# Two transformer layers: context attention, gated feed-forward with routing, causal self-attention

A Trainium2 kernel in raw Bass, and a series of changes to it. Each change is traced through the code, then its result is given.

The kernel processes 4 sequences of 512 rows as 16 row tiles of 128, and every engine runs its own instruction stream, with named semaphores as the only order between engines. Float32 operands are split into a rounded high part, copied by the scalar engine, and a remainder, subtracted by the vector engine, so that the tensor engine can form a product in three passes. In the phase between the feed-forward layers and the self-attention, a loop over `b` from -1 to `B - 1` finishes the residual rows of sequence `b + 1` while it builds the rotated queries of sequence `b`. A query row goes from `u` through `qa` and `qb` into a PSUM bank, then into `th` and `tl`, and by DMA to `q_dram`. `end_phase` drains all five engines and makes them wait for each other between phases.

## The inputs

The reference program's inputs, by name, type and shape:

~~~text
x: float32 [4, 512, 512]
ctx_512: float32 [4, 512, 128]
L0_xattn_W_k: float32 [128, 128]
L0_xattn_b_k: float32 [128]
L0_xattn_ln_gamma: float32 [512]
L0_xattn_ln_beta: float32 [512]
L0_ffn_rn_pre1: float32 [512]
L0_ffn_rn_pre2: float32 [512]
L0_ffn_rn_post1: float32 [512]
L0_ffn_rn_post2: float32 [512]
L0_ffn_rn_post: float32 [512]
L0_ffn_w_gate: float32 [512, 2048]
L0_ffn_w_up: float32 [512, 2048]
L0_ffn_w_down: float32 [2048, 512]
L0_ffn_router_w: float32 [512, 8]
L0_ffn_router_scale: float32 [512]
L0_ffn_per_expert_scale: float32 [8]
L0_ffn_we_gate: float32 [8, 512, 256]
L0_ffn_we_up: float32 [8, 512, 256]
L0_ffn_we_down: float32 [8, 256, 512]
L1_xattn_q_norm_w: float32 [512]
L1_xattn_k_norm_w: float32 [128]
L1_xattn_w_out: float32 [512, 512]
L1_ffn_w_gate: float32 [2048, 512]
L1_ffn_w_up: float32 [2048, 512]
L1_ffn_w_down: float32 [512, 2048]
~~~

## The kernel

This version passes the check below. Parts that the changes do not touch are left out, as marked.

~~~python
from contextlib import ExitStack
import concourse.bass as bass
from concourse import mybir
ALU = mybir.AluOpType
ACT = mybir.ActivationFunctionType
AX = mybir.AxisListType
F32 = mybir.dt.float32
F32R = mybir.dt.float32r
BF16 = mybir.dt.bfloat16
P = 128
CREDIT = 2
LEAD = 4
def two_layers(nc, x_in, ctx_in, ctxT_in, wkT_in, bk_in, gamma_in, beta_in, ffn_w_in, rn_pre_in, rn_post_in,
              router_in, router_scale_in, expert_scale_in, q_w_in, k_w_in, woT_in, cos_in, sin_in, out):
    B, S, D = x_in.shape
    C = ctx_in.shape[2]
    NT = B * S // P
    TB = S // P
    KD = D // P
    NH = 16
    NG = 4
    HG = NH // NG
    HD = D // NH
    E = router_in.shape[1]
    HT = ffn_w_in.shape[0] // 3
    STEPS = HT * B
    SIM_SCALE = float(D) ** -0.5
    HEAD_SCALE = float(HD) ** -0.5
    ST = 3 * HD
    ctx = ExitStack()
    with ctx:
        def sem(name):
            return ctx.enter_context(nc.semaphore(name))
        def sb(name, shape, dt=F32, scope=None):
            return (scope or ctx).enter_context(nc.sbuf_tensor(name, shape, dt))
        ps = ctx.enter_context(nc.psum_tensor("ps", [P, 8, 512], F32))
# ... lines 37 to 79 left out
        KT = sb("KT", [ST, B * NG, S], F32R)
# ... lines 81 to 131 left out
        QT = sb("QT", [ST, TB, HG, NG, P], F32R, b_scope)
        V = sb("V", [P, NT, C], F32, b_scope)
# ... lines 134 to 147 left out
        PT = sb("PT", [P, 4, HG * P], F32, b_scope)
# ... lines 149 to 158 left out
        x_dram = nc.dram_tensor("x_dram", (P, NT, D), F32, kind="Internal").ap()
        ka_dram = nc.dram_tensor("ka_dram", (P, NT, C), F32, kind="Internal").ap()
        w_dram = nc.dram_tensor("w_dram", (2, P, TB, D), F32, kind="Internal").ap()
        q_dram = nc.dram_tensor("q_dram", (2, NT, P, D), F32R, kind="Internal").ap()
        k_dram = nc.dram_tensor("k_dram", (2, B, P, S), F32R, kind="Internal").ap()
        aff_dram = nc.dram_tensor("aff_dram", (E, NT * P), F32, kind="Internal").ap()
        def sems(*names):
            return [sem(n) for n in names]
# ... lines 167 to 208 left out
        ENGINES = 5
        LN_EPS, RMS0_EPS, RMS1_EPS = 1e-5, 1e-6, 1e-5
        NU, LAG = TB * NG, 3
        def unit(n):
            return n % NU // NG, n % NG, n // NU
# ... lines 214 to 234 left out
        WAITING = [(LAG - 2, 0), (LAG - 1, 0)]
        FIRST = units_order(range(LAG), [], False)
        BODY = units_order(range(LAG, NU + LAG), WAITING, False)
        LAST = units_order(range(LAG, NU), WAITING, True)
        KEYS = [(n, kt) for n in range(NU + LAG) for kt in range(unit(n)[0] + 1)]
        PER_SEQ = TB * (TB + 1) // 2 * NG
        ACT_KEYS = [k for k in KEYS if k[1] % 2 == 0]
        DVE_KEYS = [k for k in KEYS if k[1] % 2 == 1]
        ACT_PER_SEQ, DVE_PER_SEQ = (sum(k[0] < NU for k in keys) for keys in (ACT_KEYS, DVE_KEYS))
        def bank_of(steps, i):
            before = 0 if steps is FIRST else LAG
            return 4 + (before + sum(s_[0] in ("turn", "project") for s_ in steps[:i])) % 2
        def count(b, per_seq, k):
            return b * per_seq + (k + LEAD)
        def end_of_unit(n, kt):
            return kt == unit(n)[0]
        NORMS = [(0, 0), (0, 1), (0, 2), (1, 0), (0, 3), (1, 1), (1, 2), (1, 3)]
        def row_no(k, b, i):
            return NORMS.index((k, b)) * TB + i
        def G_KINDS(b):
            return slice(0 if b + 1 < B else 1, 2 if b >= 0 else 1)
        def KINDS(b):
            return slice(0 if b + 1 < B else min(b - B + 2, 2), min(b + 2, 3))
        def end_phase(eng, n):
            eng.drain().then_inc(phase_done, 1)
            eng.wait_ge(phase_done, ENGINES * n)
        def step_no(part, i, j):
            return i * (2 * B) + (part * STEPS + j)
# ... lines 263 to 272 left out
        def _(sp):
# ... lines 274 to 296 left out
            def stream(part, i):
                for q in range(2):
                    sp.wait_ge(w_low, i * 6 + 3 * (part * HT + q + 1))
                    load(raw[:, q, :, :], ffn_w_in[bass.ds(i * 2 + (part * HT + q + 2), 1)].rearrange("o p m n -> p (o m) n")).then_inc(w_loaded[q], 16)
# ... lines 301 to 323 left out
            def residual_rows(t):
                if t < NT:
                    sp.wait_ge(g_added, t - TB + 1)
                    load(xr[:, t % TB, :], x_dram[:, t, :]).then_inc(xr_loaded[t % TB], 16)
            for b in range(B):
                sp.wait_ge(k_high, b + 1)
                load(k_dram[0, b].bitcast(F32), th[:, b % 2, :].bitcast(F32)).then_inc(k_stored, 16)
                sp.wait_ge(k_low, b + 1)
                load(k_dram[1, b].bitcast(F32), tl[:, b % 2, :].bitcast(F32)).then_inc(k_stored, 16)
                sp.wait_ge(k_stored, 32 * (b + 1))
                sp.sem_inc(k_spun, 1)
            for t in range(TB, 2 * TB):
                residual_rows(t)
            for t in range(NT):
                residual_rows(t + 2 * TB)
                sp.wait_ge(q_high, t + 1)
                load(q_dram[0, t].bitcast(F32), th[:, t % 2, :].bitcast(F32)).then_inc(q_high_stored[t % 2], 16)
                sp.wait_ge(q_low, t + 1)
                load(q_dram[1, t].bitcast(F32), tl[:, t % 2, :].bitcast(F32)).then_inc(q_low_stored[t % 2], 16)
            for q in range(2):
                sp.wait_ge(q_high_stored[q], 16 * (NT // 2))
# ... lines 345 to 357 left out
        def _(pool):
            chained = [0]
            def link(ins):
                chained[0] += 1
                ins.then_inc(pool_chain, 1)
                pool.wait_ge(pool_chain, chained[0])
# ... lines 364 to 377 left out
            nc.gpsimd.iota(desc[:, :], pattern=[[-1, E]], base=E, channel_multiplier=0,
                           allow_small_or_imprecise_dtypes=True).then_inc(consts_ready, 1)
            nc.gpsimd.memset(accD[:, :, :], 0.0).then_inc(acc_zero, 1)
            pool.wait_ge(x_spilled, 16)
# ... lines 382 to 384 left out
            def heads(a):
                return a.rearrange("p (h c) -> p h c", c=HD)
            def halves_swapped(out_, in_, table):
                mul(out=heads(out_)[:, :, 0:H2], in0=heads(in_)[:, :, H2:HD], in1=heads(table)[:, :, 0:H2], op=ALU.mult)
                return mul(out=heads(out_)[:, :, H2:HD], in0=heads(in_)[:, :, 0:H2], in1=heads(table)[:, :, H2:HD], op=ALU.mult)
            def times_table(out_, w_, table, t):
                n = out_.shape[-1] // HD
                return mul(out=heads(out_), in0=heads(w_), in1=table[:, t:t + 1, :].broadcast_to((P, n, HD)), op=ALU.mult)
# ... lines 393 to 430 left out
            def sum_parts(t):
                pool.wait_ge(g_parts, t + 1)
                mul(out=accD[:, t, :], in0=ta[:, t % TB, :], in1=tb[:, t % TB, :], op=ALU.add).then_inc(g_sum, 1)
            def query_sine(t):
                pool.wait_ge(u_ready, t + 1)
                if t >= 2:
                    pool.wait_ge(q_turned, t - 1)
                halves_swapped(qb[:, t % 2, :], u[:, t % TB, :], wsin[:, t % TB, :]).then_inc(qb_ready, 1)
            def load_queries(t, q_tile):
                for r, part in enumerate((0, 1, 0)):
                    fetch(QT[r * HD:(r + 1) * HD, t, :, :, :].rearrange("c h g n -> c h (g n)"),
                          q_tile(part).rearrange("(h c) m -> c h m", c=HD)).then_inc(qt_loaded[t], 16)
            def first_queries(t):
                pool.wait_ge(q_high_stored[t % 2], 16 * (t // 2 + 1))
                pool.wait_ge(q_low_stored[t % 2], 16 * (t // 2 + 1))
                load_queries(t, lambda part: q_dram[part, t])
# ... lines 447 to 449 left out
            for b in range(-1, B):
                for i in range(TB):
# ... lines 452 to 455 left out
                    if b == B - 1 and i == 0:
                        pool.wait_ge(g_added, NT)
                        pool.wait_ge(k_spun, B)
                        for r, part in enumerate((0, 0, 1)):
# ... lines 460 to 470 left out
        def _(pe):
            mm, turn = nc.tensor.matmul, nc.tensor.transpose
            def three(out_ap, ah, al, bh, bl, start, stop):
                mm(out_ap, ah, bh, start=start, stop=False)
                mm(out_ap, ah, bl, start=False, stop=False)
                return mm(out_ap, al, bh, start=False, stop=stop)
# ... lines 477 to 496 left out
            def down(part, i, j):
# ... lines 498 to 503 left out
                for t in range(TB):
                    tsl = slice(t * P, (t + 1) * P)
                    last = three(ps[:, 4 + t, :], hidh[:, q, tsl], hidl[:, q, tsl], wh[:, w, 2, :], wl[:, w, 2, :], True, True)
                last.then_inc(out_done, 1)
            def ffn(part, chain_start, chain_end):
                if chain_start and part:
                    gate_up(part, 0, 0)
                with pe.Fori(0, HT // 2 - 1) as i:
# ... lines 512 to 522 left out
            def project_context(b):
                pe.wait_ge(ctx_low, b + 1)
                three(ps[:, 2, :], wkh[:, :], wkl[:, :], cTh[:, :], cTl[:, :], True, True).then_inc(kv_done, 1)
                pe.wait_ge(kv_biased, b + 1)
                if b:
                    pe.wait_ge(kv_low, b)
                for j in range(TB):
                    last = turn(ps[:, 3, j * P:(j + 1) * P], kvf[:, j * P:(j + 1) * P], ident[:, :])
                last.then_inc(kv_turned, 1)
            def turn_rows(k, b):
                for i in range(TB):
                    m = row_no(k, b, i)
                    pe.wait_ge(xn_ready, m + 1)
                    if m >= 2:
                        pe.wait_ge(xt_low, m - 1)
                    for d in range(KD):
                        last = turn(ps[:, m % 2, d * P:(d + 1) * P], xn[:, m % 2, d * P:(d + 1) * P], ident[:, :])
                    last.then_inc(xt_turned, 1)
            def similarities(b):
# ... lines 542 to 548 left out
                for i in range(TB):
                    if b:
                        pe.wait_ge(a_scaled, TB * (b - 1) + i + 1)
                    isl = slice(i * P, (i + 1) * P)
                    three(ps[:, 4 + i, :], oTh[:, isl], oTl[:, isl], kvTh[:, b, :], kvTl[:, b, :], True, True).then_inc(sim_done, 1)
            project_context(0)
            turn_rows(0, 0)
# ... lines 556 to 565 left out
            def logits(b):
                bs = slice(b * S, (b + 1) * S)
                pe.wait_ge(xt_low, row_no(1, b, TB - 1) + 1)
                for d in range(KD):
                    last = three(ps[0:E, 4 + b, :], rwh[:, d, :], rwl[:, d, :], xTh[:, d, bs], xTl[:, d, bs], d == 0, d == KD - 1)
                last.then_inc(lg_done, 1)
# ... lines 572 to 575 left out
            for t in range(NT):
                last = turn(ps[:, 3, t * E:(t + 1) * E], lgT[:, t // TB, t % TB * P:(t % TB + 1) * P], ident[0:E, 0:E])
            last.then_inc(lg_turned, 1)
            gate_up(0, 0, 0)
            pe.wait_ge(aff_ready, 1)
            for t in range(NT):
                last = turn(ps[0:E, 4 + t // TB, t % TB * P:(t % TB + 1) * P], lg[:, t, :], ident[:, :])
            last.then_inc(aff_turned, 1)
            pe.wait_ge(aff_copied, 1)
            ffn(0, True, False)
            ffn(1, False, True)
            end_phase(pe, 2)
            pe.wait_ge(v_loaded, 32)
            for b in range(B):
                if b >= 2:
                    pe.wait_ge(k_low, b - 1)
                for t in range(TB):
                    last = turn(ps[:, b % 2, t * P:(t + 1) * P], ka[:, b * TB + t, :], ident[:, :])
                last.then_inc(k_turned, 1)
            pe.wait_ge(k_low, B)
            for t in range(NT):
                pe.wait_ge(qa_ready, t + 1)
                pe.wait_ge(qb_ready, t + 1)
                if t >= 2:
                    pe.wait_ge(q_low, t - 1)
                for d in range(KD):
                    dsl = slice(d * P, (d + 1) * P)
                    mm(ps[:, t % 2, dsl], qa[:, t % 2, dsl], ident[:, :], start=True, stop=False)
                    last = mm(ps[:, t % 2, dsl], qb[:, t % 2, dsl], ident[:, :], start=False, stop=True)
                last.then_inc(q_turned, 1)
            end_phase(pe, 3)
            def scores(b, n, hp):
                qt, g, db = unit(n)
                L = max(256, (qt + 1) * P)
                pe.wait_ge(exp_done, b * (2 * NU) + (2 * (n - 1) + hp + 1 + LEAD))
                if g == 0 and hp == 0:
                    pe.wait_ge(qt_loaded[qt], b * 48 + 48 * (db + 1))
                for h in (2 * hp, 2 * hp + 1):
                    mm(ps[:, h, 0:L], QT[:, qt, h, g, :],
                       KT[:, bass.ds(b * NG + (db * NG + g), 1), 0:L].rearrange("p o n -> p (o n)"), start=True, stop=True)
                    last = mm(ps[:, h, qt * P:(qt + 1) * P], identb[:, :], maskb[:, :], start=False, stop=True, skip_group_check=True)
                last.then_inc(s_done, 1)
            def bank_free(b, steps, i):
                users = [s_ for s_ in steps[:i] if s_[0] in ("turn", "project")]
                if len(users) >= 2:
                    kind, n, kt = users[-2]
                    if kind == "project":
                        pe.wait_ge(proj_added, count(b, TB, n + 1))
                    else:
                        wait_copied(b, n, kt)
# ... lines 626 to 628 left out
            def wait_copied(b, n, kt):
                if kt % 2:
                    pe.wait_ge(p_copied_dve, count(b, DVE_PER_SEQ, DVE_KEYS.index((n, kt)) + 1))
                else:
                    pe.wait_ge(p_copied_act, count(b, ACT_PER_SEQ, ACT_KEYS.index((n, kt)) + 1))
            def turn_p(b, n, kt, bank):
                if kt == 0:
                    pe.wait_ge(exp_done, count(b, 2 * NU, 2 * n + 2))
                for h in range(HG):
                    last = turn(ps[:, bank, h * P:(h + 1) * P], Pr[:, n % 2, h, kt * P:(kt + 1) * P], ident[:, :])
                last.then_inc(p_turned, 1)
            def values(b, n, kt):
# ... lines 641 to 646 left out
                for h in range(HG):
                    last = mm(ps[h * HD:(h + 1) * HD, 6 + n % 2, 0:P], Vb[:, kt, g * HD:(g + 1) * HD],
                              PT[:, KEYS.index((n, kt)) % 4, h * P:(h + 1) * P], start=(kt == 0), stop=end_of_unit(n, kt))
                last.then_inc(pv_done, 1)
                if end_of_unit(n, kt):
                    pe.wait_ge(rinv_ready, count(b, NU, n + 1))
                    turn(ps[:, 6 + n % 2, P:2 * P], rE[:, n % 4, :, :].rearrange("p h c -> p (h c)"), ident[:, :]).then_inc(o_done, 1)
            def project(b, qt, bank):
                pe.wait_ge(attn_low, count(b, TB, qt + 1))
                for g in range(NG):
                    last = three(ps[:, bank, :], aTh[:, qt % 2, g, :], aTl[:, qt % 2, g, :], woh[:, g, :], wol[:, g, :], g == 0, g == NG - 1)
                last.then_inc(proj_done, 1)
# ... lines 659 to 679 left out
            pe.wait_ge(xt_low, 3 * NT)
            ffn(2, True, True)
        @block.scalar
        def _(act):
            func = nc.scalar.activation
            chained, roots = [0], [0]
            def link(ins):
                chained[0] += 1
                ins.then_inc(act_chain, 1)
                act.wait_ge(act_chain, chained[0])
            def root():
                roots[0] += 1
                act.wait_ge(root_asked, roots[0])
                func(sd[:, :], vv[:, :], ACT.Sqrt).then_inc(root_done, 1)
            def prep(k):
                root()
                for t in range(NT):
                    act.wait_ge(xt_turned, NT * k + t + 1)
                    func(xTh[:, :, t * P:(t + 1) * P], ps[:, t % 2, :].rearrange("p (k n) -> p k n", k=KD), ACT.Copy).then_inc(xt_high, 1)
            def split_high(part, T, w, m):
                if m == 0:
# ... lines 701 to 708 left out
            def step(part, i, j, chain_end):
# ... lines 710 to 720 left out
                act.wait_ge(out_done, s + (CREDIT - 1))
                func(hidh[:, q, :], hid[:, q, :], ACT.Copy).then_inc(hid_high, 1)
            def ffn(part, chain_start, chain_end):
                if chain_start and part:
# ... lines 725 to 740 left out
            def squares(k, a, t):
                link(func(xn[:, k, :], a[:, t, :], ACT.Square, accum_out=ssq[:, k, t:t + 1]))
            def expert_squares(b):
                act.wait_ge(acc_added, 2 * STEPS - B + b + 1 + CREDIT)
                for t in range(b * TB, (b + 1) * TB):
                    squares(1, accM, t)
# ... lines 747 to 754 left out
            def a_root(kinds):
                roots[0] += 1
                act.wait_ge(root_asked, roots[0])
                func(a_sd[:, kinds, :], a_vv[:, kinds, :], ACT.Sqrt).then_inc(root_done, 1)
                act.wait_ge(rows_ready, roots[0])
            def g_root(b):
                kinds = G_KINDS(b)
                roots[0] += 1
                act.wait_ge(root_asked, roots[0])
                func(a_sd[:, kinds, :], a_vv[:, kinds, :], ACT.Sqrt).then_inc(root_done, 1)
                g_turns[0] += 1
                act.wait_ge(g_scaled, g_turns[0])
            g_turns = [0]
            def project_context(b):
                act.wait_ge(ctxT_loaded, 16 * (b + 1))
                if b:
                    act.wait_ge(kv_done, b)
                func(cTh[:, :], cT32[:, :], ACT.Copy).then_inc(ctx_high, 1)
                act.wait_ge(kv_done, b + 1)
                if b:
# ... lines 775 to 777 left out
                act.wait_ge(kv_biased, b + 1)
                func(kvTh[:, b, :], kvf[:, :], ACT.Copy).then_inc(kvT_high, 1)
                act.wait_ge(kv_turned, b + 1)
                func(kvh[:, TB * b:TB * (b + 1), :], ps[:, 3, :].rearrange("p (j c) -> p j c", c=C), ACT.Copy).then_inc(kv_high, 1)
            def normed_row(k, b, i):
                m, t = row_no(k, b, i), TB * b + i
                if m >= 2:
                    act.wait_ge(xt_turned, m - 1)
                func(xn[:, m % 2, :], x[:, t, :], ACT.Identity, bias=a_nmr[:, 2 * k, i:i + 1], scale=a_rs[:, 2 * k, i:i + 1]).then_inc(xn_ready, 1)
            def row_high(k, b, i):
                m, t = row_no(k, b, i), TB * b + i
                act.wait_ge(xt_turned, m + 1)
                if k:
                    act.wait_ge(pkv_done, b + 1)
                func(xTh[:, :, t * P:(t + 1) * P], ps[:, m % 2, :].rearrange("p (k n) -> p k n", k=KD), ACT.Copy).then_inc(xt_high, 1)
            def products_high(b):
                act.wait_ge(pkv_done, b + 1)
                if b:
                    act.wait_ge(sim_done, TB * b)
                func(oTh[:, :], ps[:, 2, :], ACT.Copy).then_inc(pkv_high, 1)
            def scaled(t):
                i = t % TB
                act.wait_ge(sim_done, t + 1)
                if t >= TB:
                    act.wait_ge(a_weighed, t - TB + 1)
                func(va[:, i, :], ps[:, 4 + i, :], ACT.Identity, bias=a_nmr[:, 1, i:i + 1], scale=a_rs[:, 1, i:i + 1]).then_inc(a_scaled, 1)
            def exponential(t):
                act.wait_ge(a_max, t + 1)
                if t >= TB:
                    act.wait_ge(a_added, t - TB + 1)
                func(vc[:, t % TB, :], vb[:, t % TB, :], ACT.Exp, bias=nma[:, t:t + 1], accum_out=sma[:, t:t + 1]).then_inc(a_exp, 1)
# ... lines 809 to 816 left out
            act.wait_ge(wk_loaded, 32)
            func(wkh[:, :], wk32[:, :], ACT.Copy).then_inc(wk_high, 1)
            project_context(0)
            a_root(KINDS(-1))
# ... lines 821 to 842 left out
            act.wait_ge(rw_scaled, 1)
            func(rwh[:, :, :], rws[:, :, :], ACT.Copy).then_inc(rw_high, 1)
            end_phase(act, 1)
            a_root(KINDS(B))
# ... lines 847 to 851 left out
            for b in range(B):
                act.wait_ge(lg_done, b + 1)
                func(lgT[:, b, :], ps[0:E, 4 + b, :], ACT.Copy).then_inc(lg_copied, 1)
            act.wait_ge(aff_asked, 1)
            func(key[:, :, :], lg2[:, :, :], ACT.Exp).then_inc(aff_exp, 1)
            act.wait_ge(aff_turned, 1)
            func(lgT, ps[0:E, 4:8, :], ACT.Copy).then_inc(aff_copied, 1)
            ffn(0, True, False)
            ffn(1, False, True)
            end_phase(act, 2)
            roots[0] += 1
            act.wait_ge(root_asked, roots[0])
            func(psd[:, :, :], pv[:, :, :], ACT.Sqrt).then_inc(root_done, 1)
            def sum_squares(t):
                act.wait_ge(g_sum, t + 1)
                if t:
                    act.wait_ge(sum_squared, t)
                func(sq[:, :], accD[:, t, :], ACT.Square, accum_out=ssq[:, 2, t:t + 1]).then_inc(sum_squared, 1)
            def query_row(t):
                if t >= TB:
                    act.wait_ge(qa_ready, t - TB + 1)
                    act.wait_ge(qb_ready, t - TB + 1)
                func(u[:, t % TB, :], x[:, t, :], ACT.Identity, bias=a_nmr[:, 1, t % TB:t % TB + 1],
                     scale=a_rs[:, 1, t % TB:t % TB + 1]).then_inc(u_ready, 1)
            def query_high(t):
                act.wait_ge(q_turned, t + 1)
                if t >= 2:
                    act.wait_ge(q_high_stored[t % 2], 16 * (t // 2))
                func(th[:, t % 2, :], ps[:, t % 2, :], ACT.Copy).then_inc(q_high, 1)
            for i in range(TB):
                sum_squares(i)
            def keys_high(b):
                if b == 0:
                    act.wait_ge(wo_loaded, 16)
                    func(woh[:, :, :], wo32[:, :, :], ACT.Copy).then_inc(wo_high, 1)
                if b < B:
                    act.wait_ge(k_turned, b + 1)
                    if b >= 2:
                        act.wait_ge(k_spun, b - 1)
                    func(th[:, b % 2, :], ps[:, b % 2, :], ACT.Copy).then_inc(k_high, 1)
            for b in range(-1, B):
                if b == 0:
                    act.wait_ge(wo_low, 1)
                    act.wait_ge(k_spun, B)
                g_root(b)
                for i in range(TB + 1):
                    if b >= 0 and i < TB:
                        query_row(b * TB + i)
                    if b >= 0 and i:
                        query_high(b * TB + i - 1)
                    if b + 2 < B and i:
                        sum_squares((b + 2) * TB + i - 1)
                    if b == -1:
                        keys_high(i)
            for s_ in (exp_done, attn_high, p_copied_act, rt_copied):
                act.sem_inc(s_, LEAD)
            end_phase(act, 3)
            def exponential(b, n, hp):
                act.wait_ge(min_ready, count(b, 2 * NU, 2 * n + hp + 1))
                if hp == 0:
                    act.wait_ge(p_turned, count(b, PER_SEQ, KEYS.index((n - 1, 0)) if n else 0))
                    act.wait_ge(rinv_ready, count(b, NU, n - 3))
                for h in (2 * hp, 2 * hp + 1):
                    last = func(Pr[:, n % 2, h, 0:(unit(n)[0] + 1) * P], ps[:, h, 0:(unit(n)[0] + 1) * P], ACT.Exp,
                                bias=mnb[:, n % 2, h:h + 1], scale=-1.0, accum_out=smb[:, n % 4, h:h + 1])
                last.then_inc(exp_done, 1)
            def copy_p(b, n, kt, bank):
                act.wait_ge(p_turned, count(b, PER_SEQ, KEYS.index((n, kt)) + 1))
                act.wait_ge(pv_done, count(b, PER_SEQ, KEYS.index((n, kt)) - 3))
                func(PT[:, KEYS.index((n, kt)) % 4, :], ps[:, bank, :], ACT.Copy).then_inc(p_copied_act, 1)
            def copy_inverses(b, n):
                act.wait_ge(o_done, count(b, NU, n + 1))
                act.wait_ge(attn_ready, count(b, NU, n - 1))
                func(rT[:, n % 2, :], ps[:, 6 + n % 2, P:2 * P], ACT.Copy).then_inc(rt_copied, 1)
            def attend(b, steps):
                due, finished = [], []
                for i, (kind, n, k) in enumerate(steps):
# ... lines 929 to 943 left out
                    elif kind == "split":
# ... lines 945 to 947 left out
                        act.wait_ge(proj_done, count(b, TB, n - 1))
                        func(aTh[:, n % 2, :, :], aT[:, n % 2, :, :], ACT.Copy).then_inc(attn_high, 1)
            exponential(0, 0, 0)
            exponential(0, 0, 1)
# ... lines 952 to 956 left out
            prep(2)
            ffn(2, True, True)
        @block.vector
        def _(dve):
            V_ = nc.vector
            chained, roots = [0], [0]
            def link(ins):
                chained[0] += 1
                ins.then_inc(dve_chain, 1)
                dve.wait_ge(dve_chain, chained[0])
# ... lines 967 to 975 left out
            def rsqrt(dst):
                newton(dst, vv[:, :], sd[:, :], r0[:, :], r1[:, :])
# ... lines 978 to 1000 left out
            def x_stats(arrivals=None):
                for t in range(NT):
                    if arrivals and t % TB == 0:
                        dve.wait_ge(arrivals[t // TB], 16)
                    last = V_.bn_stats(bst[:, t, :], x[:, t, :])
                link(last)
            def prep(k):
                def low(t):
                    dve.wait_ge(xt_high, NT * k + t + 1)
                    V_.tensor_tensor(out=xTl[:, :, t * P:(t + 1) * P], in0=ps[:, t % 2, :].rearrange("p (k n) -> p k n", k=KD),
                                     in1=xTh[:, :, t * P:(t + 1) * P].bitcast(F32), op=ALU.subtract).then_inc(xt_low, 1)
                for t in range(NT):
                    if t >= 2:
                        dve.wait_ge(xt_turned, NT * k + t - 1)
                    V_.tensor_scalar(xn[:, t % 2, :], x[:, t, :], mv[:, t, 0:1], rs[:, t:t + 1], ALU.subtract, ALU.mult).then_inc(xn_ready, 1)
                    if t >= 1:
                        low(t - 1)
                low(NT - 1)
# ... lines 1019 to 1028 left out
            def hidden(part, i, j, nxt):
# ... lines 1030 to 1041 left out
                dve.wait_ge(hid_high, s + 1)
                V_.tensor_tensor(out=hidl[:, q, :], in0=hid[:, q, :], in1=hidh[:, q, :].bitcast(F32), op=ALU.subtract).then_inc(hid_low, 1)
            def add(part, i, j):
                s, b = step_no(part, i, j), j % B
                acc = (accD, accM, x)[part][:, TB * b:TB * (b + 1), :]
                dve.wait_ge(out_done, s + (CREDIT + 1))
                dve.wait_ge(acc_added, s + (CREDIT - 1))
                V_.tensor_tensor(out=acc, in0=acc, in1=ps[:, 4:8, :], op=ALU.add).then_inc(acc_added, 1)
# ... lines 1050 to 1071 left out
            def project_context(b):
                dve.wait_ge(ctx_high, b + 1)
                V_.tensor_tensor(out=cTl[:, :], in0=cT32[:, :], in1=cTh[:, :].bitcast(F32), op=ALU.subtract).then_inc(ctx_low, 1)
                dve.wait_ge(kvT_high, b + 1)
                V_.tensor_tensor(out=kvTl[:, b, :], in0=kvf[:, :], in1=kvTh[:, b, :].bitcast(F32), op=ALU.subtract).then_inc(kvT_low, 1)
                dve.wait_ge(kv_high, b + 1)
                V_.tensor_tensor(out=kvl[:, TB * b:TB * (b + 1), :], in0=ps[:, 3, :].rearrange("p (j c) -> p j c", c=C),
                                 in1=kvh[:, TB * b:TB * (b + 1), :].bitcast(F32), op=ALU.subtract).then_inc(kv_low, 1)
            def row_stats(k, b):
                for i in range(TB):
                    V_.bn_stats(a_bst[:, 2 * k, i, :], x[:, TB * b + i, :])
            def row_low(k, b, i):
                m, t = row_no(k, b, i), TB * b + i
                dve.wait_ge(xt_high, m + 1)
                V_.tensor_tensor(out=xTl[:, :, t * P:(t + 1) * P], in0=ps[:, m % 2, :].rearrange("p (k n) -> p k n", k=KD),
                                 in1=xTh[:, :, t * P:(t + 1) * P].bitcast(F32), op=ALU.subtract).then_inc(xt_low, 1)
            def products_low(b):
                dve.wait_ge(pkv_high, b + 1)
                V_.tensor_tensor(out=oTl[:, :], in0=ps[:, 2, :], in1=oTh[:, :].bitcast(F32), op=ALU.subtract).then_inc(pkv_low, 1)
            def weighed(t):
                i = t % TB
                dve.wait_ge(a_weighed, t + 1)
                link(V_.tensor_tensor_reduce(vb[:, i, :], vb[:, i, :], betaB[:, :], 1.0, -3.0e38, ALU.add, ALU.max, mxa[:, t:t + 1]))
                V_.tensor_scalar(nma[:, t:t + 1], mxa[:, t:t + 1], -1.0, None, ALU.mult).then_inc(a_max, 1)
            def residual(t):
                i = t % TB
                dve.wait_ge(a_exp, t + 1)
                link(V_.reciprocal(rca[:, t:t + 1], sma[:, t:t + 1]))
                V_.scalar_tensor_tensor(out=x[:, t, :], in0=vc[:, i, :], scalar=rca[:, t:t + 1], in1=x[:, t, :],
                                        op0=ALU.mult, op1=ALU.add).then_inc(a_added, 1)
# ... lines 1102 to 1140 left out
            dve.wait_ge(rw_high, 1)
            V_.tensor_tensor(out=rwl[:, :, :], in0=rws[:, :, :], in1=rwh[:, :, :].bitcast(F32), op=ALU.subtract).then_inc(rw_low, 1)
            end_phase(dve, 1)
            a_deviations(KINDS(B))
# ... lines 1145 to 1154 left out
            def over_e(a):
                return a.unsqueeze(2).broadcast_to((P, NT, E))
            descB = desc[:, :].unsqueeze(1).broadcast_to((P, NT, E))
            link(V_.tensor_copy(lg[:, :, :], ps[:, 3, 0:NT * E].rearrange("p (t e) -> p t e", e=E)))
            def largest(src, m, oh):
                link(V_.tensor_reduce(m[:, :], src[:, :, :], AX.X, ALU.max))
                link(V_.tensor_tensor(out=key[:, :, :], in0=src[:, :, :], in1=over_e(m[:, :]), op=ALU.is_equal))
                link(V_.tensor_tensor(out=key[:, :, :], in0=key[:, :, :], in1=descB, op=ALU.mult))
                link(V_.tensor_reduce(pk[:, :], key[:, :, :], AX.X, ALU.max))
                link(V_.tensor_tensor(out=oh[:, :, :], in0=key[:, :, :], in1=over_e(pk[:, :]), op=ALU.is_equal))
            largest(lg, m1, oh1)
            link(V_.scalar_tensor_tensor(out=lg2[:, :, :], in0=oh1[:, :, :], scalar=-3.0e38, in1=lg[:, :, :], op0=ALU.mult, op1=ALU.add))
            largest(lg2, m2, oh2)
            V_.tensor_tensor(out=lg2[:, :, :], in0=lg[:, :, :], in1=over_e(m1[:, :]), op=ALU.subtract).then_inc(aff_asked, 1)
            link(V_.tensor_tensor(out=oh1[:, :, :], in0=oh1[:, :, :], in1=oh2[:, :, :], op=ALU.add))
            dve.wait_ge(aff_exp, 1)
            link(V_.tensor_tensor(out=key[:, :, :], in0=key[:, :, :], in1=oh1[:, :, :], op=ALU.mult))
            link(V_.tensor_reduce(m1[:, :], key[:, :, :], AX.X, ALU.add))
            link(V_.reciprocal(m2[:, :], m1[:, :]))
            link(V_.tensor_tensor(out=key[:, :, :], in0=key[:, :, :], in1=over_e(m2[:, :]), op=ALU.mult))
            dve.wait_ge(small_loaded, 96)
            V_.tensor_tensor(out=lg[:, :, :], in0=key[:, :, :], in1=pesB[:, :].unsqueeze(1).broadcast_to((P, NT, E)), op=ALU.mult).then_inc(aff_ready, 1)
            dve.wait_ge(acc_zero, 1)
            ffn(0, True, False)
            dve.wait_ge(acc_zero, 2)
            ffn(1, False, True)
            end_phase(dve, 2)
            for k in range(2):
                last = V_.tensor_scalar(pv[:, k, :], ssq[:, k, :], 1.0 / D, RMS0_EPS, ALU.mult, ALU.add)
            link(last)
            newton(rr[:, :, :], pv[:, :, :], psd[:, :, :], py[:, :, :], pz[:, :, :])
            dve.wait_ge(post_loaded, 48)
            def parts(t):
                if t >= TB:
                    dve.wait_ge(g_sum, t - TB + 1)
                    dve.wait_ge(g_added, t - TB + 1)
                V_.scalar_tensor_tensor(out=ta[:, t % TB, :], in0=accD[:, t, :], scalar=rr[:, 0, t:t + 1], in1=postB[:, 0, :], op0=ALU.mult, op1=ALU.mult)
                V_.scalar_tensor_tensor(out=tb[:, t % TB, :], in0=accM[:, t, :], scalar=rr[:, 1, t:t + 1], in1=postB[:, 1, :],
                                        op0=ALU.mult, op1=ALU.mult).then_inc(g_parts, 1)
            def final(t):
                V_.scalar_tensor_tensor(out=accD[:, t, :], in0=accD[:, t, :], scalar=a_rs[:, 0, t % TB:t % TB + 1], in1=postB[:, 2, :],
                                        op0=ALU.mult, op1=ALU.mult).then_inc(g_final, 1)
            def add_residual(t):
                dve.wait_ge(xr_loaded[t % TB], 16 * (t // TB + 1))
                dve.wait_ge(g_final, t + 1)
                V_.tensor_tensor(out=x[:, t, :], in0=accD[:, t, :], in1=xr[:, t % TB, :], op=ALU.add).then_inc(g_added, 1)
            def new_stats(t):
                dve.wait_ge(g_added, t + 1)
                V_.bn_stats(a_bst[:, 1, t % TB, :], x[:, t, :])
            def query_cosine(t):
                dve.wait_ge(u_ready, t + 1)
                if t >= 2:
                    dve.wait_ge(q_turned, t - 1)
                V_.tensor_tensor(out=qa[:, t % 2, :], in0=u[:, t % TB, :], in1=wcos[:, t % TB, :], op=ALU.mult).then_inc(qa_ready, 1)
            def query_low(t):
                dve.wait_ge(q_high, t + 1)
                if t >= 2:
                    dve.wait_ge(q_low_stored[t % 2], 16 * (t // 2))
                V_.tensor_tensor(out=tl[:, t % 2, :], in0=ps[:, t % 2, :], in1=th[:, t % 2, :].bitcast(F32), op=ALU.subtract).then_inc(q_low, 1)
            def g_deviations(b):
                kinds = G_KINDS(b)
                if b + 1 < B:
                    dve.wait_ge(sum_squared, (b + 2) * TB)
                if b >= 0:
                    for i in range(TB):
                        last = V_.bn_aggr(a_mv[:, 1, i, :], a_bst[:, 1, i, :])
                    link(last)
                    last = V_.tensor_scalar(a_vv[:, 1, :], a_mv[:, 1, :, 1], 1.0 + RMS1_EPS, RMS1_EPS * LN_EPS, ALU.mult, ALU.add)
                if b + 1 < B:
                    last = V_.tensor_scalar(a_vv[:, 0, :], ssq[:, 2, (b + 1) * TB:(b + 2) * TB], 1.0 / D, RMS0_EPS, ALU.mult, ALU.add)
                link(last)
                newton(a_rs[:, kinds, :], a_vv[:, kinds, :], a_sd[:, kinds, :], a_r0[:, kinds, :], a_r1[:, kinds, :])
                if b >= 0:
                    link(V_.scalar_tensor_tensor(out=a_nmr[:, 1, :], in0=a_mv[:, 1, :, 0], scalar=-1.0, in1=a_rs[:, 1, :], op0=ALU.mult, op1=ALU.mult))
                dve.sem_inc(g_scaled, 1)
            for i in range(TB):
                parts(i)
            def keys_low(b):
                if b == 0:
                    dve.wait_ge(wo_high, 1)
                    V_.tensor_tensor(out=wol[:, :, :], in0=wo32[:, :, :], in1=woh[:, :, :].bitcast(F32), op=ALU.subtract).then_inc(wo_low, 1)
                dve.wait_ge(k_high, b + 1)
                if b >= 2:
                    dve.wait_ge(k_spun, b - 1)
                V_.tensor_tensor(out=tl[:, b % 2, :], in0=ps[:, b % 2, :], in1=th[:, b % 2, :].bitcast(F32), op=ALU.subtract).then_inc(k_low, 1)
            for b in range(-1, B):
                g_deviations(b)
                if b == 0:
                    dve.wait_ge(b_loaded, 32)
                    dve.wait_ge(k_spun, B)
                for i in range(TB + 1):
                    if b >= 0 and i < TB:
                        query_cosine(b * TB + i)
                    if b + 1 < B and i < TB:
                        final((b + 1) * TB + i)
                    if b >= 0 and i:
                        query_low(b * TB + i - 1)
                    if b + 1 < B and i < TB:
                        add_residual((b + 1) * TB + i)
                    if b + 2 < B and i < TB:
                        parts((b + 2) * TB + i)
                    if b + 1 < B and i < TB:
                        new_stats((b + 1) * TB + i)
                    if b == -1 and i < TB:
                        keys_low(i)
                dve.drain()
            end_phase(dve, 3)
            def minimum(b, n, hp):
                dve.wait_ge(s_done, count(b, 2 * NU, 2 * n + hp + 1))
                V_.tensor_reduce(mnb[:, n % 2, 2 * hp:2 * hp + 2], ps[:, 2 * hp:2 * hp + 2, 0:(unit(n)[0] + 1) * P], AX.X, ALU.min).then_inc(min_ready, 1)
            def inverse(b, n):
                dve.wait_ge(exp_done, count(b, 2 * NU, 2 * n + 2))
                dve.wait_ge(o_done, count(b, NU, n - 3))
                V_.reciprocal(rcb[:, n % 4, :], smb[:, n % 4, :]).then_inc(recip_done, 1)
            def spread_inverse(b, n):
                dve.wait_ge(recip_done, count(b, NU, n + 1))
                V_.tensor_copy(rE[:, n % 4, :, :], rcb[:, n % 4, :].unsqueeze(2).broadcast_to((P, HG, HD))).then_inc(rinv_ready, 1)
            def normed(b, n):
                qt, g, _ = unit(n)
                if g == 0:
                    dve.wait_ge(attn_low, count(b, TB, n // NG - 1))
                dve.wait_ge(rt_copied, count(b, NU, n + 1))
                V_.tensor_tensor(out=aT[:, qt % 2, g, :], in0=ps[:, 6 + n % 2, 0:P], in1=rT[:, n % 2, :], op=ALU.mult).then_inc(attn_ready, 1)
            def copy_p(b, n, kt, bank):
                dve.wait_ge(p_turned, count(b, PER_SEQ, KEYS.index((n, kt)) + 1))
                dve.wait_ge(pv_done, count(b, PER_SEQ, KEYS.index((n, kt)) - 3))
                V_.tensor_copy(PT[:, KEYS.index((n, kt)) % 4, :], ps[:, bank, :]).then_inc(p_copied_dve, 1)
            def attend(b, steps):
                finished = []
                for i, (kind, n, k) in enumerate(steps):
# ... lines 1285 to 1296 left out
                    elif kind == "turn":
                        if steps is LAST and (n, k) == (NU - 1, 0):
                            inverse(b, n)
                            spread_inverse(b, n)
# ... lines 1301 to 1304 left out
                    elif kind == "split":
# ... lines 1306 to 1308 left out
                        V_.tensor_tensor(out=aTl[:, n % 2, :, :], in0=aT[:, n % 2, :, :], in1=aTh[:, n % 2, :, :].bitcast(F32),
                                         op=ALU.subtract).then_inc(attn_low, 1)
                    elif kind == "project":
                        dve.wait_ge(proj_done, count(b, TB, n + 1))
# ... lines 1313 to 1325 left out
            prep(2)
            ffn(2, True, True)
def kernel(**inputs):
    import numpy as np
    import concourse.bacc as bacc
    from concourse.bass_utils import run_bass_kernel_spmd
    def a(name):
        return np.asarray(inputs[name])
    def tiles(gate, up, down):
        n = down.shape[0] // P
        cols = [w.reshape(-1, P, n, P).transpose(2, 1, 0, 3).reshape(n, P, 1, -1) for w in (gate, up)]
        return np.concatenate([*cols, down.reshape(n, P, 1, -1)], axis=2)
# ... lines 1338 to 1342 left out
    HD, T = 32, 512
# ... lines 1344 to 1347 left out
    def with_halves_swapped(w):
        return np.stack([w, w.reshape(-1, 2, HD // 2)[:, ::-1].reshape(-1)])
    def columns(w):
        return w.reshape(-1, P).T
# ... lines 1352 to 1362 left out
    for name, v in arrays.items():
        v = np.ascontiguousarray(v)
        given[f"in_{name}"] = v
        args.append(nc.dram_tensor(f"in_{name}", v.shape, mybir.dt.from_np(v.dtype), kind="ExternalInput").ap())
    shape = a("x").shape
    out = nc.dram_tensor("out_x", shape, F32, kind="ExternalOutput").ap()
# ... lines 1369 to 1372 left out
~~~

## The check

Each version is built for the chip and then run in the instruction-level simulator with its race detector on. The run must end, and the outputs must be finite and agree with the reference within bounds. A version can fail by a data race (a PSUM bank conflict among them), a semaphore race, a deadlock, NaN or inf, wrong values, a read of memory that it has not written, or a refusal by the build. The simulator fills memory that was never written with NaN and refuses most reads of bytes that still belong to an earlier tile.

## Change 1, to the kernel above

~~~diff
--- before.py
+++ after.py
@@ -596,12 +596,12 @@
             for t in range(NT):
                 pe.wait_ge(qa_ready, t + 1)
                 pe.wait_ge(qb_ready, t + 1)
-                if t >= 2:
-                    pe.wait_ge(q_low, t - 1)
+                if t >= TB:
+                    pe.wait_ge(q_low, t - TB + 1)
                 for d in range(KD):
                     dsl = slice(d * P, (d + 1) * P)
-                    mm(ps[:, t % 2, dsl], qa[:, t % 2, dsl], ident[:, :], start=True, stop=False)
-                    last = mm(ps[:, t % 2, dsl], qb[:, t % 2, dsl], ident[:, :], start=False, stop=True)
+                    mm(ps[:, t % TB, dsl], qa[:, t % 2, dsl], ident[:, :], start=True, stop=False)
+                    last = mm(ps[:, t % TB, dsl], qb[:, t % 2, dsl], ident[:, :], start=False, stop=True)
                 last.then_inc(q_turned, 1)
             end_phase(pe, 3)
             def scores(b, n, hp):
@@ -877,7 +877,8 @@
                 act.wait_ge(q_turned, t + 1)
                 if t >= 2:
                     act.wait_ge(q_high_stored[t % 2], 16 * (t // 2))
-                func(th[:, t % 2, :], ps[:, t % 2, :], ACT.Copy).then_inc(q_high, 1)
+                    act.wait_ge(q_low, t - 1)
+                func(th[:, t % 2, :], ps[:, t % TB, :], ACT.Copy).then_inc(q_high, 1)
             for i in range(TB):
                 sum_squares(i)
             def keys_high(b):
@@ -894,12 +895,12 @@
                     act.wait_ge(wo_low, 1)
                     act.wait_ge(k_spun, B)
                 g_root(b)
-                for i in range(TB + 1):
+                for i in range(TB + 2):
                     if b >= 0 and i < TB:
                         query_row(b * TB + i)
-                    if b >= 0 and i:
-                        query_high(b * TB + i - 1)
-                    if b + 2 < B and i:
+                    if b >= 0 and i >= 2:
+                        query_high(b * TB + i - 2)
+                    if b + 2 < B and 1 <= i <= TB:
                         sum_squares((b + 2) * TB + i - 1)
                     if b == -1:
                         keys_high(i)
@@ -1187,7 +1188,6 @@
             def parts(t):
                 if t >= TB:
                     dve.wait_ge(g_sum, t - TB + 1)
-                    dve.wait_ge(g_added, t - TB + 1)
                 V_.scalar_tensor_tensor(out=ta[:, t % TB, :], in0=accD[:, t, :], scalar=rr[:, 0, t:t + 1], in1=postB[:, 0, :], op0=ALU.mult, op1=ALU.mult)
                 V_.scalar_tensor_tensor(out=tb[:, t % TB, :], in0=accM[:, t, :], scalar=rr[:, 1, t:t + 1], in1=postB[:, 1, :],
                                         op0=ALU.mult, op1=ALU.mult).then_inc(g_parts, 1)
@@ -1210,7 +1210,7 @@
                 dve.wait_ge(q_high, t + 1)
                 if t >= 2:
                     dve.wait_ge(q_low_stored[t % 2], 16 * (t // 2))
-                V_.tensor_tensor(out=tl[:, t % 2, :], in0=ps[:, t % 2, :], in1=th[:, t % 2, :].bitcast(F32), op=ALU.subtract).then_inc(q_low, 1)
+                V_.tensor_tensor(out=tl[:, t % 2, :], in0=ps[:, t % TB, :], in1=th[:, t % 2, :].bitcast(F32), op=ALU.subtract).then_inc(q_low, 1)
             def g_deviations(b):
                 kinds = G_KINDS(b)
                 if b + 1 < B:
@@ -1242,21 +1242,21 @@
                 if b == 0:
                     dve.wait_ge(b_loaded, 32)
                     dve.wait_ge(k_spun, B)
-                for i in range(TB + 1):
+                for i in range(TB + 2):
                     if b >= 0 and i < TB:
                         query_cosine(b * TB + i)
                     if b + 1 < B and i < TB:
                         final((b + 1) * TB + i)
-                    if b >= 0 and i:
-                        query_low(b * TB + i - 1)
-                    if b + 1 < B and i < TB:
-                        add_residual((b + 1) * TB + i)
+                    if b >= 0 and i >= 2:
+                        query_low(b * TB + i - 2)
                     if b + 2 < B and i < TB:
                         parts((b + 2) * TB + i)
                     if b + 1 < B and i < TB:
-                        new_stats((b + 1) * TB + i)
+                        add_residual((b + 1) * TB + i)
                     if b == -1 and i < TB:
                         keys_low(i)
+                    if b + 1 < B and 1 <= i <= TB:
+                        new_stats((b + 1) * TB + i - 1)
                 dve.drain()
             end_phase(dve, 3)
             def minimum(b, n, hp):
~~~

The query products rotate over `TB` PSUM banks, `query_high` and `query_low` trail by two rows, `parts` drops its `g_added` wait and precedes `add_residual`, and `new_stats` trails by one row. Two things are to be checked: whether each `ps` bank and `th` slot is fully read before its refill, and whether `g_sum` alone guarantees that `parts` may rewrite its `ta` and `tb` slots.

Row `t` fills bank `t % TB` once `q_low` reaches `t - TB + 1`, which `query_low(t - 4)` raises after reading that bank. That call had itself waited for `query_high(t - 4)`, so both readers are done. Rows 0 to 3 follow `pe.wait_ge(k_low, B)`. For `th`, `query_high(t)` waits for `16 * (t // 2)`, the stores of all earlier rows of its parity, and for `q_low` at `t - 1`, raised by `query_low(t - 2)`. Those are the slot's readers. Passes 2 to 5 give both trailing calls rows 0 to 3 once, and each such wait names an earlier row.

`parts(t)` rewrites slot `t % TB` of `ta` and `tb`, whose reader is `sum_parts(t - 4)`; `g_sum` at `t - TB + 1` marks that addition as complete. `add_residual` reads `accD` and `xr`, never `ta` or `tb`, so the dropped `g_added` wait protected neither slot. `new_stats` takes rows 0 to 3 in passes 1 to 4, each after its own `g_added` count, and all of them precede `dve.drain()` and `g_deviations`.

Verdict: it passes the check.

Result: the version passed the check.

## Change 2, on top of change 1

~~~diff
--- before.py
+++ after.py
@@ -1242,7 +1242,7 @@
                 if b == 0:
                     dve.wait_ge(b_loaded, 32)
                     dve.wait_ge(k_spun, B)
-                for i in range(TB + 2):
+                for i in range(TB + 1):
                     if b >= 0 and i < TB:
                         query_cosine(b * TB + i)
                     if b + 1 < B and i < TB:
~~~

The vector engine's row loop is shortened from `TB + 2` to `TB + 1` passes, with the calls inside it and their row offsets unchanged. Two things are to be checked: whether `new_stats` still reaches every row of the next sequence, and whether `query_low` runs for every row of each sequence, so that `q_low` reaches each count awaited and stands for the right row.

With `TB + 1` = 5 passes, `i` runs from 0 to 4. `new_stats` is guarded by `1 <= i <= TB` and takes rows 0 to 3, so `a_bst` is complete before `dve.drain()` and `g_deviations`.

`query_low(b * TB + i - 2)` needs `i >= 2`, so it runs for rows 0, 1 and 2 of a sequence and never for row 3. `q_low` rises by three per sequence, while its waiters count four. In `b = 1` the calls for rows 4, 5 and 6 supply counts 4, 5 and 6, which admit `query_high` for rows 5, 6 and 7. The sync engine also takes count 4 for row 3 and stores `tl` slot 1, which still holds row 1. That wrong value would show only in the output.

In `b = 2`, `query_high(8)` waits for `q_low` at 7 and the count is 6. The next increment belongs to `query_low(8)`, in pass 2, which waits for `q_high` at 9. Only `query_high(8)` raises that, so the scalar and vector engines hold each other for good.

Verdict: it deadlocks.

Result: the version deadlocked.

~~~text
DeadlockException: Deadlock detected!
simulate(): machine quiescent with 38 timeline(s) still parked — deadlock:
  Core 0: ACT waits for DVE, DVE waits for ACT.
  The program has branches, so an instruction said to be still to come may never run.
  Core 0: ACT is stuck at I-6003 (Activation, kernel.py:881): q_low (Sem207) is 6 and must be >= 7. DVE I-8369 (TensorTensor, kernel.py:1213) would add 1, but comes 1 instruction after I-8368, whe
~~~

## Change 3, on top of change 1

~~~diff
--- before.py
+++ after.py
@@ -1247,8 +1247,10 @@
                         query_cosine(b * TB + i)
                     if b + 1 < B and i < TB:
                         final((b + 1) * TB + i)
-                    if b >= 0 and i >= 2:
-                        query_low(b * TB + i - 2)
+                    if b >= 0 and i:
+                        query_low(b * TB + i - 1)
+                    if b + 1 < B and i < TB:
+                        add_residual((b + 1) * TB + i)
                     if b + 2 < B and i < TB:
                         parts((b + 2) * TB + i)
                     if b + 1 < B and i < TB:
~~~

In the vector engine's loop of `TB + 2` passes, `query_low` moves to one row behind `query_cosine`, and an `add_residual` call is inserted before `parts`, with the later one kept. Two things are to be checked: whether each `query_low` call names a row whose `q_high` count can arrive at that point, and whether `g_added` rises once per row as its waiters assume.

`query_low(b * TB + i - 1)` now runs for `i` = 1 to 5, which names five rows per sequence. In pass 5 of `b = 0` it is `query_low(4)`, which waits for `q_high` at 5. `query_high(4)` needs `q_turned` at 5, hence `qa_ready` at 5 from `query_cosine(4)`, which stands behind it in the loop for `b = 1`. That would be a circular wait, but not before `b = 0`; `b = -1` comes first and calls no `query_low`.

In pass 0 of `b = -1` the vector engine issues `final(0)`, `add_residual(0)`, `parts(4)` and `add_residual(0)` again. In the version it starts from, `parts` waits only on `g_sum`, here at 1, which answers `parts(0)` from before the loop. The second call waits on `xr_loaded[0]` at 16 and on `g_final` at 1, neither raised by the first call. It therefore writes `x[:, 0, :]` with no order against the first write.

`g_added` also rises by two per row. The two writes store equal sums, yet the doubled count and the circular wait would harm a chip.

Verdict: it fails with a data race.

Result: the version failed with a data race.

~~~text
RaceCondition: Single-core race (core 0)
WRITE(x) without proper synchronization with prior op WRITE(x) which is DVE instruction #1067, but this WRITE is only synchronized with DVE instructions through #1066.
Prior Instruction I-8115 : DVE TensorTensor wait:S[g_final]>=1 out=[dt.float32@x_set:[[8192, 128], [1, 512]]] in=[dt.float32@accD_set:[[8192, 128], [1, 512]], dt.float32@xr_set:[[2048, 128], [1, 512]]] op=AluOpType.add  update:S[g_added]++1
Current Instruction I-8121 : DVE TensorTensor wait:S[g_final]>=1 out=[dt.float32@x_set:[[8192, 128], [1, 512]]] in=[dt.float32@accD_set:[[8192, 128], [1, 512]], dt.float32@xr_set:[[2048, 128], [1, 512]]] op=AluOpType.add  update:S[g_added]++1
~~~
